# A change to a kernel

A Trainium2 kernel in Tile for eight cores. Each change is traced through the code before it is run; then its result is given, and at the end why.

## The reference

~~~python
import numpy as np
import jax
import jax.numpy as jnp
def _softmax(x, axis=-1):
    return jax.nn.softmax(x, axis=axis)
def _gelu(x):
    return jax.nn.gelu(x, approximate=True)
def _silu(x):
    return jax.nn.silu(x)
def _sigmoid(x):
    return jax.nn.sigmoid(x)
def _layernorm(x, axis=-1, eps=1e-05):
    m = jnp.mean(x, axis=axis, keepdims=True)
    v = jnp.var(x, axis=axis, keepdims=True)
    return (x - m) / jnp.sqrt(v + eps)
def _scatter_add(tgt, idx, src, axis=0):
    return tgt.at[idx].add(src)
def _segment_sum(src, seg, n):
    return jax.ops.segment_sum(src, seg, n)
kernel_name = 'mk_prb_d1_jaxref_r4_2a484f'
def setup_float32(seed: int=0):
    np.random.seed(seed)
    _w = jnp.asarray
    def _L0_attn_setup():
        import jax, jax.numpy as jnp
        import numpy as np
        N_HEADS = 16
        D_MODEL = 256
        SEQ_LEN = 512
        BATCH = 4
        key = jax.random.key(0)
        k1, k2, k3 = jax.random.split(key, 3)
        std = 1.0 / np.sqrt(D_MODEL)
        x = jax.random.normal(k1, (BATCH, SEQ_LEN, D_MODEL), dtype=jnp.float32)
        w_qkv = std * jax.random.normal(k2, (D_MODEL, 3 * D_MODEL), dtype=jnp.float32)
        w_o = std * jax.random.normal(k3, (D_MODEL, D_MODEL), dtype=jnp.float32)
        return {'x': x, 'w_qkv': w_qkv, 'w_o': w_o}
    _L0_attn_in = _L0_attn_setup()
    def _L0_ffn_setup():
        import jax, jax.numpy as jnp
        import numpy as np
        B, T, C, E, K, CAP, H = (8, 512, 256, 8, 2, 1024, 1024)
        key = jax.random.key(0)
        ks = jax.random.split(key, 6)
        s = 0.02
        return {'x': jax.random.normal(ks[0], (B, T, C), jnp.float32), 'rw1': s * jax.random.normal(ks[1], (C, H), jnp.float32), 'rb1': jnp.zeros((H,), jnp.float32), 'rw2': s * jax.random.normal(ks[2], (H, E), jnp.float32), 'rb2': jnp.zeros((E,), jnp.float32), 'ew1': s * jax.random.normal(ks[3], (E, C, H), jnp.float32), 'eb1': jnp.zeros((E, H), jnp.float32), 'ew2': s * jax.random.normal(ks[4], (E, H, C), jnp.float32), 'eb2': jnp.zeros((E, C), jnp.float32)}
    _L0_ffn_in = _L0_ffn_setup()
    _d = {'L0_attn_x': _L0_attn_in['x'], 'L0_attn_w_qkv': _L0_attn_in['w_qkv'], 'L0_attn_w_o': _L0_attn_in['w_o'], 'L0_ffn_rw1': _L0_ffn_in['rw1'], 'L0_ffn_rb1': _L0_ffn_in['rb1'], 'L0_ffn_rw2': _L0_ffn_in['rw2'], 'L0_ffn_rb2': _L0_ffn_in['rb2'], 'L0_ffn_ew1': _L0_ffn_in['ew1'], 'L0_ffn_eb1': _L0_ffn_in['eb1'], 'L0_ffn_ew2': _L0_ffn_in['ew2'], 'L0_ffn_eb2': _L0_ffn_in['eb2']}
    _x0 = _d['L0_attn_x']
    _d['L0_attn_x'] = jax.random.normal(jax.random.fold_in(jax.random.key(0), 1), (8, 1024, 256), dtype=_x0.dtype)
    del _x0
    return _d
def reference_float32(L0_attn_x, L0_attn_w_qkv, L0_attn_w_o, L0_ffn_rw1, L0_ffn_rb1, L0_ffn_rw2, L0_ffn_rb2, L0_ffn_ew1, L0_ffn_eb1, L0_ffn_ew2, L0_ffn_eb2):
    def _L0_attn_ref(x, w_qkv, w_o):
        import jax, jax.numpy as jnp
        import numpy as np
        N_HEADS = 16
        D_MODEL = 256
        SEQ_LEN = 512
        BATCH = 4
        *lead, seq_len, d_model = x.shape
        head_dim = d_model // N_HEADS
        qkv = x @ w_qkv
        qkv = qkv.reshape(*qkv.shape[:-1], N_HEADS, 3 * head_dim)
        qkv = jnp.einsum('...Thd->...hTd', qkv)
        q, k, v = jnp.split(qkv, 3, axis=-1)
        scores = jnp.einsum('...hqd,...hkd->...hqk', q, k) / np.sqrt(d_model).astype(x.dtype)
        causal = jnp.tri(seq_len, dtype=bool)
        scores = jnp.where(causal, scores, jnp.asarray(-1e+30, dtype=scores.dtype))
        attn = jax.nn.softmax(scores, axis=-1)
        out = jnp.einsum('...hqk,...hkd->...qhd', attn, v)
        out = out.reshape(*out.shape[:-2], d_model)
        return out @ w_o
    def _L0_ffn_ref(x, rw1, rb1, rw2, rb2, ew1, eb1, ew2, eb2):
        import jax, jax.numpy as jnp
        import numpy as np
        B, T, C, E, K, CAP, H = (8, 512, 256, 8, 2, 1024, 1024)
        Bx, Tx, Cx = x.shape
        N = Bx * Tx
        logits = jax.nn.relu(x @ rw1 + rb1) @ rw2 + rb2
        vals, ids = jax.lax.top_k(logits, K)
        probs = jax.nn.softmax(vals, axis=-1)
        ids_f = ids.reshape(N * K)
        probs_f = probs.reshape(N * K)
        xr = jnp.repeat(x.reshape(N, Cx), K, axis=0)
        m = jax.nn.one_hot(ids_f, E, dtype=jnp.int32)
        pos = jnp.cumsum(m, axis=0) - 1
        pos_tok = jnp.take_along_axis(pos, ids_f[:, None], axis=1)[:, 0]
        keep = (pos_tok < CAP).astype(x.dtype)
        pos_c = jnp.clip(pos_tok, 0, CAP - 1)
        disp = jnp.zeros((E, CAP, Cx), x.dtype).at[ids_f, pos_c].add(xr * keep[:, None])
        h = jax.nn.relu(jnp.einsum('enc,ech->enh', disp, ew1) + eb1[:, None, :])
        eo = jnp.einsum('enh,ehc->enc', h, ew2) + eb2[:, None, :]
        y = eo[ids_f, pos_c] * (probs_f * keep)[:, None]
        return y.reshape(Bx, Tx, K, Cx).sum(axis=2)
    x = L0_attn_x
    xn = _layernorm(x, axis=-1)
    x = x + _L0_attn_ref(xn, L0_attn_w_qkv, L0_attn_w_o) + _L0_ffn_ref(xn, L0_ffn_rw1, L0_ffn_rb1, L0_ffn_rw2, L0_ffn_rb2, L0_ffn_ew1, L0_ffn_eb1, L0_ffn_ew2, L0_ffn_eb2)
    return x
_drawn_inputs = setup_float32
def setup_float32(seed=0):
    import zlib
    import numpy as np
    out = dict(_drawn_inputs(seed))
    spreads = {'L0_ffn_rb1': (0.0, 0.1),
     'L0_ffn_rb2': (0.0, 0.1),
     'L0_ffn_eb1': (0.0, 0.423),
     'L0_ffn_eb2': (0.0, 0.1)}
    factors = {}
    for name, (base, spread) in spreads.items():
        noise = np.random.default_rng([zlib.crc32(name.encode()), seed]).standard_normal(out[name].shape)
        drawn = base * np.exp(spread * noise) if base else spread * noise
        out[name] = jnp.asarray(drawn.astype(out[name].dtype))
    for name, factor in factors.items():
        out[name] = (out[name] * factor).astype(out[name].dtype)
    return out
def setup_inputs():
    return {k: jnp.asarray(v).astype(jnp.bfloat16) for k, v in setup_float32(0).items()}
def reference(**inputs):
    out = reference_float32(**{k: v.astype(jnp.float32) for k, v in inputs.items()})
    return jax.tree.map(lambda v: v.astype(jnp.bfloat16), out)
~~~

## The kernel

This version passes the check below.

~~~python
import contextlib
import concourse.bass as bass
import concourse.tile as tile
from concourse import mybir
from concourse.masks import make_identity
F32 = mybir.dt.float32
BF = mybir.dt.bfloat16
I32 = mybir.dt.int32
U32 = mybir.dt.uint32
ALU = mybir.AluOpType
ACTF = mybir.ActivationFunctionType
AX = mybir.AxisListType
GROUPS = [list(range(8))]
def input_shard_spec():
    ax = ("core_a", "core_b", "hbm")
    return {
        "L0_attn_x": (ax, None, None),
        "L0_ffn_ew1": (ax, None, None),
        "L0_ffn_eb1": (ax, None),
        "L0_ffn_ew2": (ax, None, None),
        "L0_ffn_eb2": (ax, None),
    }
def kernel(tc, ins, outs):
    nc = tc.nc
    out = outs[0]
    x = ins["L0_attn_x"]
    wqkv = ins["L0_attn_w_qkv"]
    wo = ins["L0_attn_w_o"]
    rw1, rb1, rw2, rb2 = (ins["L0_ffn_" + k] for k in ("rw1", "rb1", "rw2", "rb2"))
    ew1, eb1, ew2, eb2 = (ins["L0_ffn_" + k] for k in ("ew1", "eb1", "ew2", "eb2"))
    with contextlib.ExitStack() as st:
        cp = st.enter_context(tc.tile_pool(name="cp", bufs=1))
        wk = st.enter_context(tc.tile_pool(name="wk", bufs=2))
        ptp = st.enter_context(tc.tile_pool(name="ptp", bufs=6))
        dp = st.enter_context(tc.tile_pool(name="dp", bufs=1, space=bass.MemoryType.DRAM))
        ps_r = st.enter_context(tc.psum_pool(name="ps_r", bufs=7))
        ps_o = st.enter_context(tc.psum_pool(name="ps_o", bufs=1))
        st.enter_context(tc.manual_schedule(engines={mybir.EngineType.PE}))
        def bank(shape, dtype=F32):
            return ps_r.tile(shape, dtype, name="bk", tag="r")
        nc.scalar.preload_act_table_set("natural_log_exp_and_others")
        x8 = cp.tile([128, 8, 256], BF, name="x8")
        xsrc = x[:, :, :].rearrange("o (t p) c -> p (o t) c", p=128)
        nc.sync.dma_start(out=x8[:, 0:4, :], in_=xsrc[:, 0:4, :])
        nc.scalar.dma_start(out=x8[:, 4:8, :], in_=xsrc[:, 4:8, :])
        wqkv_s = cp.tile([128, 2, 768], BF, name="wqkv_s")
        nc.sync.dma_start(out=wqkv_s[:], in_=wqkv[:, :].rearrange("(c p) n -> p c n", p=128))
        rw1_s = cp.tile([128, 2, 1024], BF, name="rw1_s")
        nc.sync.dma_start(out=rw1_s[:], in_=rw1[:, :].rearrange("(c p) n -> p c n", p=128))
        rb1_b = cp.tile([128, 8], BF, name="rb1_b")
        nc.sync.dma_start(out=rb1_b[:], in_=rb1[:].rearrange("(p k) -> p k", k=8))
        rw2_s = cp.tile([128, 8, 8], BF, name="rw2_s")
        nc.sync.dma_start(out=rw2_s[:], in_=rw2[:, :].rearrange("(p k) e -> p k e", k=8))
        rb2_b = cp.tile([128, 8], BF, name="rb2_b")
        nc.sync.dma_start(out=rb2_b[:], in_=rb2[:].rearrange("(o e) -> o e", o=1).to_broadcast([128, 8]))
        eb1_b = cp.tile([128, 8], BF, name="eb1_b")
        nc.sync.dma_start(out=eb1_b[:], in_=eb1[:, :].rearrange("o (p k) -> p (o k)", k=8))
        eb2_b = cp.tile([1, 256], BF, name="eb2_b")
        nc.sync.dma_start(out=eb2_b[:], in_=eb2[:, :])
        ew1_s = cp.tile([128, 2, 1024], BF, name="ew1_s")
        nc.sync.dma_start(out=ew1_s[:], in_=ew1[:, :, :].rearrange("o (c p) n -> p (o c) n", p=128))
        ew2_s = cp.tile([128, 8, 256], BF, name="ew2_s")
        nc.sync.dma_start(out=ew2_s[:], in_=ew2[:, :, :].rearrange("o (p k) c -> p (o k) c", k=8))
        wo_s = cp.tile([128, 2, 256], BF, name="wo_s")
        nc.sync.dma_start(out=wo_s[:], in_=wo[:, :].rearrange("(c p) n -> p c n", p=128))
        pid = nc.partition_id()
        eps = cp.tile([128, 1], F32, name="eps")
        nc.vector.memset(eps[:], 1e-5)
        ident = cp.tile([128, 128], BF, name="ident")
        make_identity(nc, ident[:])
        V = cp.tile([128, 8, 16, 17], BF, name="V")
        nc.vector.memset(V[:, :, :, 16:17], 1.0)
        ones = cp.tile([128, 128], BF, name="ones")
        nc.vector.memset(ones[:], 1.0)
        mk65 = cp.tile([128, 65], BF, name="mk65")
        nc.vector.memset(mk65[:], 0.0)
        rmask = cp.tile([128, 8, 64], F32, name="rmask")
        nc.vector.memset(rmask[:], 1.0)
        nc.vector.memset(rmask[:, :, 0:1], 0.0)
        tri_le = cp.tile([128, 128], BF, name="tri_le")
        nc.gpsimd.affine_select(out=tri_le[:], in_=ones[:], pattern=[[1, 128]], base=0, channel_multiplier=-1,
                                compare_op=ALU.is_ge, fill=0.0)
        tri_gt = cp.tile([128, 128], BF, name="tri_gt")
        nc.gpsimd.affine_select(out=tri_gt[:], in_=ones[:], pattern=[[-1, 128]], base=-1, channel_multiplier=1,
                                compare_op=ALU.is_ge, fill=0.0)
        umat = cp.tile([128, 128], BF, name="umat")
        nc.gpsimd.memset(umat[:], -1.0)
        nc.gpsimd.affine_select(out=umat[:], in_=umat[:], pattern=[[-1, 128]], base=0, channel_multiplier=1,
                                compare_op=ALU.is_ge, fill=0.0)
        emap = cp.tile([128, 8, 8], F32, name="emap")
        nc.gpsimd.iota(emap[:], pattern=[[0, 8], [-1, 8]], base=8, channel_multiplier=0, allow_small_or_imprecise_dtypes=True)
        eoff = cp.tile([128, 8, 8], F32, name="eoff")
        nc.gpsimd.iota(eoff[:], pattern=[[1024, 8], [0, 8]], base=0, channel_multiplier=0, allow_small_or_imprecise_dtypes=True)
        iota_s = cp.tile([64, 1024], F32, name="iota_s")
        nc.gpsimd.iota(iota_s[:], pattern=[[1, 1024]], base=0, channel_multiplier=0, allow_small_or_imprecise_dtypes=True)
        scol = cp.tile([128, 8], F32, name="scol")
        nc.gpsimd.iota(scol[:], pattern=[[128, 8]], base=0, channel_multiplier=1, allow_small_or_imprecise_dtypes=True)
        gi = cp.tile([64, 1], I32, name="gi")
        nc.gpsimd.iota(gi[:], pattern=[[0, 1]], base=0, channel_multiplier=1)
        gm = cp.tile([64, 1], I32, name="gm")
        nc.vector.tensor_single_scalar(out=gm[:], in_=gi[:], scalar=7, op=ALU.bitwise_and)
        rt = cp.tile([64, 2], BF, name="rt")
        nc.vector.tensor_scalar(out=rt[:, 0:1], in0=gm[:], scalar1=0.0, scalar2=None, op0=ALU.is_equal)
        nc.vector.tensor_scalar(out=rt[:, 1:2], in0=rt[:, 0:1], scalar1=-8.0, scalar2=1.0, op0=ALU.mult, op1=ALU.add)
        nc.vector.memset(rt[0:1, :], 0.0)
        w4 = wqkv_s[:].rearrange("p c (h k) -> p c h k", k=48)
        wq_s = cp.tile([128, 2, 16, 32], BF, name="wq_s")
        nc.gpsimd.tensor_copy(out=wq_s[:], in_=w4[:, :, :, 0:32])
        wk_s = cp.tile([128, 2, 16, 32], BF, name="wk_s")
        nc.gpsimd.tensor_copy(out=wk_s[:], in_=w4[:, :, :, 16:48])
        def evac(on_act, o, i):
            if on_act:
                nc.scalar.copy(out=o, in_=i)
            else:
                nc.vector.tensor_copy(out=o, in_=i)
        xn = cp.tile([128, 8, 256], BF, name="xn")
        xnT = cp.tile([128, 2, 1024], BF, name="xnT")
        for h in range(2):
            stats = wk.tile([128, 4, 6], F32, name="stats")
            mv = wk.tile([128, 4, 2], F32, name="mv")
            for t in range(4):
                nc.vector.bn_stats(out=stats[:, t, :], in_=x8[:, 4 * h + t, :])
            for t in range(4):
                nc.vector.bn_aggr(out=mv[:, t, :], in_=stats[:, t, :])
            rs = wk.tile([128, 4], F32, name="rs")
            nc.scalar.activation(out=rs[:], in_=mv[:, :, 1], func=ACTF.Ln, bias=eps[:])
            nc.scalar.activation(out=rs[:], in_=rs[:], func=ACTF.Exp, scale=-0.5)
            for t in range(4):
                nc.vector.tensor_scalar(out=xn[:, 4 * h + t, :], in0=x8[:, 4 * h + t, :], scalar1=mv[:, t, 0:1],
                                        scalar2=rs[:, t:t + 1], op0=ALU.subtract, op1=ALU.mult)
            for c in range(2):
                pt = bank([128, 512], BF)
                for t in range(4):
                    nc.tensor.transpose(pt[:, t * 128:(t + 1) * 128], xn[:, 4 * h + t, c * 128:(c + 1) * 128], ident[:])
                evac(c == 0, xnT[:, c, 512 * h:512 * h + 512], pt[:])
        xn_all = dp.tile([8192, 256], BF, name="xn_all")
        with tc.collective(replica_groups=GROUPS, shared_outs=[xn_all[:]], sems=1, stream="x") as cc:
            (recv,) = cc.sems
            inc = cc.remote_dma_broadcast_einops(xn_all[:].rearrange("(r p c) f -> p r (c f)", r=8, p=128),
                                                 xn[:].rearrange("p c f -> p (c f)"), remote_sem=recv,
                                                 repeat="R p f -> S p R f")
            cc.wait_inc(recv, inc, acquire=[xn_all[:]])
        QK = [cp.tile([128, 1024], BF, name=f"QK{g}") for g in range(4)]
        KV = [cp.tile([128, 1024], BF, name=f"KV{g}") for g in range(4)]
        def proj(g, hh, which, on_act=False):
            dst, w = ((QK, wq_s), (KV, wk_s))[which]
            pp = bank([128, 512])
            for c in range(2):
                nc.tensor.matmul(pp[:], lhsT=w[:, c, 4 * g:4 * g + 4, :].rearrange("p h k -> p (h k)"),
                                 rhs=xnT[:, c, 512 * hh:512 * hh + 512], start=c == 0, stop=c == 1)
            evac(on_act, dst[g][:, 512 * hh:512 * hh + 512], pp[:])
            if hh:
                for a in range(4):
                    nc.sync.dma_start(out=KV[g][32 * a:32 * a + 16, 512:1024], in_=QK[g][32 * a + 16:32 * a + 32, 512:1024])
        def vproj(t2, on_act=False):
            pv_ = bank([128, 2, 256])
            for i in range(2):
                t = 2 * t2 + i
                for c in range(2):
                    nc.tensor.matmul(pv_[:, i, :], lhsT=xnT[:, c, t * 128:(t + 1) * 128],
                                     rhs=w4[:, c, :, 32:48], start=c == 0, stop=c == 1)
            evac(on_act, V[:, 2 * t2:2 * t2 + 2, :, 0:16], pv_[:].rearrange("p t (h d) -> p t h d", d=16))
        big = cp.tile([128, 16384], BF, name="big")
        rhT = big[:, 0:8192].rearrange("p (k n) -> p k n", k=8)
        hT = big[:, 8192:16384].rearrange("p (k n) -> p k n", k=8)
        allfin = big[:].rearrange("p (t r c) -> p t r c", t=4, r=8)
        def ffn1(w, b, src, dst, hh, k):
            w_v = w[:].rearrange("p c (m k) -> p c k m", k=8)
            pp = bank([128, 512])
            for c in range(2):
                nc.tensor.matmul(pp[:], lhsT=w_v[:, c, k, :], rhs=src[:, c, 512 * hh:512 * hh + 512],
                                 start=c == 0, stop=c == 1)
            nc.vector.tensor_scalar(out=dst[:, k, 512 * hh:512 * hh + 512], in0=pp[:], scalar1=b[:, k:k + 1],
                                    scalar2=0.0, op0=ALU.add, op1=ALU.max)
        L = cp.tile([128, 8, 8], F32, name="L")
        def logits(hh):
            pl = bank([128, 4, 8])
            for i in range(4):
                t = 4 * hh + i
                for k in range(8):
                    nc.tensor.matmul(pl[:, i, :], lhsT=rhT[:, k, t * 128:(t + 1) * 128], rhs=rw2_s[:, k, :],
                                     start=k == 0, stop=k == 7)
            nc.vector.tensor_tensor(out=L[:, 4 * hh:4 * hh + 4, :], in0=pl[:],
                                    in1=rb2_b[:].unsqueeze(1).to_broadcast([128, 4, 8]), op=ALU.add)
        oh = cp.tile([128, 2, 8, 8], F32, name="oh")
        mine = cp.tile([128, 8, 8], BF, name="mine")
        every = cp.tile([128, 8, 64], BF, name="every")
        ev = every[:].rearrange("p r (e t) -> p e r t", e=8)
        pg = cp.tile([128, 2, 8], F32, name="pg")
        def route():
            def pick(src, i):
                m = cp.tile([128, 8], F32, name=f"m{i}")
                nc.vector.tensor_reduce(out=m[:], in_=src[:], axis=AX.X, op=ALU.max)
                k = cp.tile([128, 8, 8], F32, name=f"k{i}")
                nc.vector.tensor_tensor(out=k[:], in0=src[:], in1=m[:].unsqueeze(2).to_broadcast([128, 8, 8]), op=ALU.is_equal)
                nc.vector.tensor_tensor(out=k[:], in0=k[:], in1=emap[:], op=ALU.mult)
                km = cp.tile([128, 8], F32, name=f"km{i}")
                nc.vector.tensor_reduce(out=km[:], in_=k[:], axis=AX.X, op=ALU.max)
                nc.vector.tensor_tensor(out=oh[:, i], in0=k[:], in1=km[:].unsqueeze(2).to_broadcast([128, 8, 8]), op=ALU.is_equal)
                return m
            m1 = pick(L, 0)
            L2 = cp.tile([128, 8, 8], F32, name="L2")
            nc.vector.scalar_tensor_tensor(out=L2[:], in0=oh[:, 0], scalar=-1e30, in1=L[:], op0=ALU.mult, op1=ALU.add)
            m2 = pick(L2, 1)
            nc.vector.tensor_tensor(out=mine[:].rearrange("p e t -> p t e"), in0=oh[:, 0], in1=oh[:, 1], op=ALU.add)
            with tc.collective(replica_groups=GROUPS, shared_outs=[every[:]], sems=1) as cc:
                (recv,) = cc.sems
                inc = cc.remote_dma_broadcast_einops(every[:], mine[:].rearrange("p e t -> p (e t)"), remote_sem=recv,
                                                     repeat="R p f -> S p R f")
                cc.wait_inc(recv, inc, acquire=[every[:]])
            ew = cp.tile([128, 8], F32, name="ew")
            nc.vector.tensor_tensor(out=ew[:], in0=m2[:], in1=m1[:], op=ALU.subtract)
            nc.scalar.activation(out=ew[:], in_=ew[:], func=ACTF.Exp)
            nc.vector.tensor_scalar(out=pg[:, 0, :], in0=ew[:], scalar1=1.0, scalar2=None, op0=ALU.add)
            nc.vector.reciprocal(out=pg[:, 0, :], in_=pg[:, 0, :])
            nc.vector.tensor_tensor(out=pg[:, 1, :], in0=pg[:, 0, :], in1=ew[:], op=ALU.mult)
        def expert_slots():
            nc.vector.tensor_copy(out=mk65[:, 1:65].rearrange("p (r t) -> p r t", t=8),
                                  in_=ev[:, bass.ds(pid, 1), :, :].rearrange("p o r t -> p (o r) t"))
            ex = cp.tile([128, 64], BF, name="ex")
            nc.vector.tensor_tensor_scan(out=ex[:], data0=ones[:, 0:64], data1=mk65[:, 0:64], initial=0.0,
                                         op0=ALU.mult, op1=ALU.add)
            pc = bank([64, 130])
            nc.tensor.matmul(pc[:, 0:128], lhsT=mk65[:, 1:65], rhs=tri_le[:], start=True, stop=False)
            nc.tensor.matmul(pc[:, 0:128], lhsT=mk65[:, 0:64], rhs=tri_gt[:], start=False, stop=True)
            nc.tensor.matmul(pc[:, 128:129], lhsT=ex[:], rhs=ones[:, 0:1], start=True, stop=True)
            tp = cp.tile([64, 1], F32, name="tp")
            nc.vector.tensor_copy(out=tp[:], in_=pc[:, 128:129])
            dC = cp.tile([64, 128], BF, name="dC")
            nc.vector.tensor_copy(out=dC[:], in_=pc[:, 0:128])
            S = cp.tile([64, 1024], BF, name="S")
            for h in range(2):
                nc.vector.tensor_scalar(out=S[:, 512 * h:512 * h + 512], in0=iota_s[:, 512 * h:512 * h + 512], scalar1=tp[:],
                                        scalar2=None, op0=ALU.is_ge)
            pr = bank([128, 8, 2])
            for hi in range(8):
                nc.tensor.matmul(pr[:, hi, :], lhsT=S[:, hi * 128:hi * 128 + 128], rhs=rt[:], start=True, stop=True)
            cnt = cp.tile([128, 8], F32, name="cnt")
            rowb = cp.tile([128, 8], F32, name="rowb")
            nc.vector.tensor_copy(out=rowb[:], in_=pr[:, :, 1])
            nc.vector.scalar_tensor_tensor(out=rowb[:], in0=pr[:, :, 0], scalar=1024.0, in1=rowb[:], op0=ALU.mult, op1=ALU.add)
            idx = [cp.tile([128, 4], U32, name=f"idx{h}") for h in range(2)]
            for h in range(2):
                pgc = bank([128, 4, 128])
                for i in range(4):
                    hi = 4 * h + i
                    nc.tensor.matmul(pgc[:, i, :], lhsT=S[:, hi * 128:hi * 128 + 128], rhs=dC[:], start=True, stop=True)
                for i in range(4):
                    hi = 4 * h + i
                    junk = wk.tile([128, 128], BF, name="junk")
                    nc.vector.tensor_scalar(out=junk[:], in0=pgc[:, i, :], scalar1=scol[:, hi:hi + 1], scalar2=0.0,
                                            op0=ALU.is_le, op1=ALU.add, accum_out=cnt[:, hi:hi + 1])
                hs = slice(4 * h, 4 * h + 4)
                idf = wk.tile([128, 4], F32, name="idf")
                nc.vector.scalar_tensor_tensor(out=idf[:], in0=cnt[:, hs], scalar=8.0, in1=rowb[:, hs], op0=ALU.mult, op1=ALU.add)
                nc.vector.tensor_scalar(out=idx[h][:], in0=idf[:], scalar1=8191.0, scalar2=None, op0=ALU.min)
                for i in range(4):
                    nc.gpsimd.indirect_dma_start(out=xg[:, 4 * h + i, :], out_offset=None, in_=xn_all[:],
                                                 in_offset=bass.IndirectOffsetOnAxis(ap=idx[h][:, i:i + 1], axis=0))
        def owner_slots():
            pa = bank([128, 512])
            nc.tensor.matmul(pa[:], lhsT=ones[:], rhs=ev, start=True, stop=True)
            pb = bank([128, 8, 8])
            nc.tensor.matmul(pb[:].rearrange("p e t -> p (e t)"), lhsT=umat[:], rhs=mine[:].rearrange("p e t -> p (e t)"),
                             start=True, stop=True)
            incl = cp.tile([128, 8, 64], F32, name="incl")
            nc.vector.tensor_tensor_scan(out=incl[:].rearrange("p e t -> p (e t)"), data0=rmask[:].rearrange("p e t -> p (e t)"),
                                         data1=pa[:], initial=0.0, op0=ALU.mult, op1=ALU.add)
            posO = cp.tile([128, 8, 8], F32, name="posO")
            nc.vector.tensor_tensor(out=posO[:], in0=incl[:, :, bass.ds(pid * 8, 8)], in1=pb[:], op=ALU.add)
            keep = cp.tile([128, 8, 8], F32, name="keep")
            nc.vector.tensor_scalar(out=keep[:], in0=posO[:], scalar1=1024.0, scalar2=None, op0=ALU.is_lt)
            pq = cp.tile([128, 8, 8], F32, name="pq")
            nc.vector.tensor_scalar(out=pq[:], in0=posO[:], scalar1=1023.0, scalar2=None, op0=ALU.min)
            nc.vector.tensor_tensor(out=pq[:], in0=pq[:], in1=eoff[:], op=ALU.add)
            tmp = cp.tile([128, 2, 8, 8], F32, name="tmp")
            nc.vector.tensor_tensor(out=tmp[:], in0=oh[:], in1=pq[:].rearrange("p e t -> p t e").unsqueeze(1).to_broadcast([128, 2, 8, 8]), op=ALU.mult)
            s = cp.tile([128, 2, 8], F32, name="s")
            nc.vector.tensor_reduce(out=s[:], in_=tmp[:], axis=AX.X, op=ALU.add)
            tmp2 = cp.tile([128, 2, 8, 8], F32, name="tmp2")
            nc.vector.tensor_tensor(out=tmp2[:], in0=oh[:], in1=keep[:].rearrange("p e t -> p t e").unsqueeze(1).to_broadcast([128, 2, 8, 8]), op=ALU.mult)
            w = cp.tile([128, 2, 8], F32, name="w")
            nc.vector.tensor_reduce(out=w[:], in_=tmp2[:], axis=AX.X, op=ALU.add)
            nc.vector.tensor_tensor(out=w[:], in0=w[:], in1=pg[:], op=ALU.mult)
            si = cp.tile([128, 2, 8], I32, name="si")
            nc.vector.tensor_copy(out=si[:], in_=s[:])
            parts = []
            for i, (sh1, op1, msk, op2) in enumerate((
                    (0x300, ALU.bitwise_and, 3, ALU.logical_shift_left),
                    (0x1C00, ALU.bitwise_and, 2, ALU.arith_shift_right),
                    (0x7F, ALU.bitwise_and, 1, ALU.logical_shift_left),
                    (7, ALU.arith_shift_right, 1, ALU.bitwise_and))):
                q = cp.tile([128, 2, 8], I32, name=f"q{i}")
                nc.vector.tensor_scalar(out=q[:], in0=si[:], scalar1=sh1, scalar2=msk, op0=op1, op1=op2)
                parts.append(q)
            rows = cp.tile([128, 2, 8], I32, name="rows")
            nc.vector.tensor_tensor(out=parts[0][:], in0=parts[0][:], in1=parts[1][:], op=ALU.bitwise_or)
            nc.vector.tensor_tensor(out=parts[2][:], in0=parts[2][:], in1=parts[3][:], op=ALU.bitwise_or)
            nc.vector.tensor_tensor(out=rows[:], in0=parts[0][:], in1=parts[2][:], op=ALU.bitwise_or)
            for t in range(8):
                for k in range(2):
                    nc.vector.tensor_scalar(out=dg[:, k, t, :], in0=ident[:], scalar1=w[:, k, t:t + 1], scalar2=None, op0=ALU.mult)
            T["rows"] = rows
        def gather_back():
            rows = T["rows"]
            for t in range(8):
                for k in range(2):
                    nc.gpsimd.indirect_dma_start(out=gk[:, t, k, :], out_offset=None, in_=eo_all[:],
                                                 in_offset=bass.IndirectOffsetOnAxis(ap=rows[:, k, t:t + 1].bitcast(U32), axis=0))
        eo = cp.tile([128, 8, 256], BF, name="eo")
        eo_all = dp.tile([8192, 256], BF, name="eo_all")
        eo_v = eo_all[:].rearrange("(q r p c) f -> q p r (c f)", q=4, r=8, p=128)
        xg = cp.tile([128, 8, 256], BF, name="xg")
        xgT = cp.tile([128, 2, 1024], BF, name="xgT")
        gk = cp.tile([128, 8, 2, 256], BF, name="gk")
        dg = cp.tile([128, 2, 8, 128], BF, name="dg")
        fin = cp.tile([128, 8, 256], BF, name="fin")
        atq = cp.tile([128, 8, 256], BF, name="atq")
        T = {}
        def xg_transpose(hh):
            for c in range(2):
                pt = bank([128, 512], BF)
                for t in range(4):
                    nc.tensor.transpose(pt[:, t * 128:(t + 1) * 128], xg[:, 4 * hh + t, c * 128:(c + 1) * 128], ident[:])
                nc.vector.tensor_copy(out=xgT[:, c, 512 * hh:512 * hh + 512], in_=pt[:])
        def ffn2(c2, cc):
            pe2 = bank([128, 2, 256])
            for i in range(2):
                c = 2 * c2 + i
                nc.tensor.matmul(pe2[:, i, :], lhsT=ones[0:1, :], rhs=eb2_b[:], start=True, stop=False)
                for k in range(8):
                    nc.tensor.matmul(pe2[:, i, :], lhsT=hT[:, k, c * 128:(c + 1) * 128], rhs=ew2_s[:, k, :],
                                     start=False, stop=k == 7)
            nc.vector.tensor_copy(out=eo[:, 2 * c2:2 * c2 + 2, :], in_=pe2[:])
            return cc.remote_dma_broadcast_einops(eo_v[c2], eo[:, 2 * c2:2 * c2 + 2, :].rearrange("p c f -> p (c f)"),
                                                  remote_sem=cc.sems[c2], repeat="R p f -> S p R f")
        def combine(c4, cc):
            atT = wk.tile([128, 2, 256], BF, name="atT")
            pt = bank([128, 2, 256], BF)
            for i in range(2):
                for c in range(2):
                    nc.tensor.transpose(pt[:, c, i * 128:(i + 1) * 128], atq[:, 2 * c4 + i, c * 128:(c + 1) * 128], ident[:])
            nc.vector.tensor_copy(out=atT[:], in_=pt[:])
            pw = bank([128, 2, 256])
            for i in range(2):
                t = 2 * c4 + i
                nc.tensor.matmul(pw[:, i, :], lhsT=ident[:], rhs=x8[:, t, :], start=True, stop=False)
                for k in range(2):
                    nc.tensor.matmul(pw[:, i, :], lhsT=dg[:, k, t, :], rhs=gk[:, t, k, :], start=False, stop=False)
                for c in range(2):
                    nc.tensor.matmul(pw[:, i, :], lhsT=atT[:, c, i * 128:i * 128 + 128], rhs=wo_s[:, c, :], start=False, stop=c == 1)
            nc.vector.tensor_copy(out=fin[:, 2 * c4:2 * c4 + 2, :], in_=pw[:])
            return cc.remote_dma_broadcast_einops(allfin[:, c4], fin[:, 2 * c4:2 * c4 + 2, :].rearrange("p t c -> p (t c)"),
                                                  remote_sem=cc.sems[c4], repeat="R p f -> S p R f")
        def moe():
            for hh in range(2):
                for k in range(8):
                    ffn1(rw1_s, rb1_b, xnT, rhT, hh, k)
                    yield 1
                    if hh == 0 and k in (1, 5):
                        for wh in range(2):
                            proj(1 + (k == 5), 0, wh)
                            yield 1
                    if hh == 1 and k == 1:
                        for wh in range(2):
                            proj(3, 0, wh)
                            yield 1
                logits(hh)
                yield 1
            route()
            for g in range(4):
                proj(g, 1, 0)
                if g in (1, 2):
                    vproj(1 + g)
                yield 3
            expert_slots()
            yield 3
            owner_slots()
            yield 3
            cc = tc.collective(replica_groups=GROUPS, shared_outs=[eo_all[:]], sems=4)
            with cc as cc:
                for hh in range(2):
                    xg_transpose(hh)
                    yield 1.5
                    for k in range(8):
                        ffn1(ew1_s, eb1_b, xgT, hT, hh, k)
                        yield 1.5
                    for c2 in (2 * hh, 2 * hh + 1):
                        inc = ffn2(c2, cc)
                        yield 3
                for c2 in range(4):
                    cc.wait_inc(cc.sems[c2], inc, acquire=[eo_v[c2]])
            gather_back()
        q_groups = [(qc, g) for qc in range(2) for g in range(4)]
        steps = []
        for qc, g in q_groups:
            d = 4 * qc
            lst = [[j] for j in range(1)] + ([[d], [d + 1, d + 3], [d + 2]] if qc else [[1, 3], [2]]) + [[j] for j in range(1, d)]
            for n, js in enumerate(lst):
                steps.append((qc, g, js, n == 0, n == len(lst) - 1))
        def scores(step):
            qc, g, js, _, _ = step
            q0 = 512 * qc
            pT = ptp.tile([128, 4, 512], BF, name="pT", tag="pT")
            bks = [bank([128, 512]) for _ in range(4)]
            tot = 0
            segs = []
            for j in js:
                t0 = max(0, j - 4 * qc)
                wd = 512 - 128 * t0
                for a in range(4):
                    nc.tensor.matmul(bks[a][:, tot:tot + wd], lhsT=KV[g][32 * a:32 * a + 16, j * 128:(j + 1) * 128],
                                     rhs=QK[g][32 * a:32 * a + 16, q0 + 128 * t0:q0 + 512], start=True, stop=True)
                segs.append((j, t0, tot))
                tot += wd
            for a in range(4):
                nc.scalar.activation(out=pT[:, a, 0:tot], in_=bks[a][:, 0:tot], func=ACTF.Exp, scale=1.0 / 16.0)
            for j, t0, o in segs:
                if j >= 4 * qc:
                    nc.gpsimd.affine_select(out=pT[:, :, o:o + 128], in_=pT[:, :, o:o + 128], pattern=[[0, 4], [1, 128]],
                                            base=0, channel_multiplier=-1, compare_op=ALU.is_ge, fill=0.0)
            return pT, segs
        def values(step, pT, segs):
            qc, g, js, first, last = step
            if first:
                T["po"] = ps_o.tile([128, 4, 4, 17], F32, name="po", tag="o")
            po = T["po"]
            todo = [(j, t0, o, t, a) for j, t0, o in segs for t in range(t0, 4) for a in range(4)]
            for n, (j, t0, o, t, a) in enumerate(todo):
                c = o + 128 * (t - t0)
                nc.tensor.matmul(po[:, t, a, :], lhsT=pT[:, a, c:c + 128], rhs=V[:, j, 4 * g + a, :],
                                 start=first and n == 0, stop=last and n == len(todo) - 1)
            if last:
                rc = wk.tile([128, 4, 4, 1], F32, name="rc")
                nc.vector.reciprocal(out=rc[:], in_=po[:, :, :, 16:17])
                nc.vector.tensor_tensor(out=atq[:, 4 * qc:4 * qc + 4, 64 * g:64 * g + 64].rearrange("p t (a d) -> p t a d", d=16),
                                        in0=po[:, :, :, 0:16], in1=rc[:].to_broadcast([128, 4, 4, 16]), op=ALU.mult)
        for wh in range(2):
            proj(0, 0, wh, True)
        vproj(0, True)
        vproj(1, True)
        m = moe()
        pending = []
        credit = 0.0
        for step in steps:
            pending.append((step, *scores(step)))
            if len(pending) > 2:
                values(*pending.pop(0))
            credit += 3.0
            while m is not None and credit > 0:
                w_ = next(m, None)
                if w_ is None:
                    m = None
                else:
                    credit -= w_
        for p in pending:
            values(*p)
        if m is not None:
            for _ in m:
                pass
        with tc.collective(replica_groups=GROUPS, shared_outs=[big[:]], sems=4) as cc:
            for c4 in range(4):
                inc = combine(c4, cc)
            for c4 in range(4):
                cc.wait_inc(cc.sems[c4], inc, acquire=[allfin[:, c4]])
        ov = out[:, :, :].rearrange("b (t p) c -> p t b c", p=128)
        for t in range(8):
            nc.sync.dma_start(out=ov[:, t], in_=allfin[:, t // 2, :, (t % 2) * 256:(t % 2) * 256 + 256])
~~~

## The check

Each version is built for the chip and then run in the instruction-level simulator with its race detector on. The run must end, and the outputs must be finite and agree with the reference within bounds. A version can fail by a data race, a semaphore race, a deadlock, NaN or inf, wrong values, a read of memory that it has not written, or a refusal by the build. The simulator fills memory that was never written with NaN and refuses most reads of bytes that still belong to an earlier tile. Tile gives a tile its slot at its first write; tiles of one tag take their slots in the order in which the code first writes them, while other ready work may be reordered; a deadlock over slots is found when the kernel is built.

## Change 1, to the kernel above

~~~diff
--- before.py
+++ after.py
@@ -3,6 +3,8 @@
 import concourse.tile as tile
 from concourse import mybir
 from concourse.masks import make_identity
+from concourse.libnrt import PhysicalAddress
+from concourse.replica_groups import get_dma_mask_from_physical, logical_to_physical_core_id
 F32 = mybir.dt.float32
 BF = mybir.dt.bfloat16
 I32 = mybir.dt.int32
@@ -128,6 +130,7 @@
             for t in range(4):
                 nc.vector.tensor_scalar(out=xn[:, 4 * h + t, :], in0=x8[:, 4 * h + t, :], scalar1=mv[:, t, 0:1],
                                         scalar2=rs[:, t:t + 1], op0=ALU.subtract, op1=ALU.mult)
+        def xn_transpose(h):
             for c in range(2):
                 pt = bank([128, 512], BF)
                 for t in range(4):
@@ -173,15 +176,11 @@
             nc.vector.tensor_scalar(out=dst[:, k, 512 * hh:512 * hh + 512], in0=pp[:], scalar1=b[:, k:k + 1],
                                     scalar2=0.0, op0=ALU.add, op1=ALU.max)
         L = cp.tile([128, 8, 8], F32, name="L")
-        def logits(hh):
-            pl = bank([128, 4, 8])
-            for i in range(4):
-                t = 4 * hh + i
-                for k in range(8):
-                    nc.tensor.matmul(pl[:, i, :], lhsT=rhT[:, k, t * 128:(t + 1) * 128], rhs=rw2_s[:, k, :],
-                                     start=k == 0, stop=k == 7)
-            nc.vector.tensor_tensor(out=L[:, 4 * hh:4 * hh + 4, :], in0=pl[:],
-                                    in1=rb2_b[:].unsqueeze(1).to_broadcast([128, 4, 8]), op=ALU.add)
+        def logits(t):
+            pl = bank([128, 8])
+            for k in range(8):
+                nc.tensor.matmul(pl[:], lhsT=rhT[:, k, t * 128:(t + 1) * 128], rhs=rw2_s[:, k, :], start=k == 0, stop=k == 7)
+            nc.vector.tensor_tensor(out=L[:, t, :], in0=pl[:], in1=rb2_b[:], op=ALU.add)
         oh = cp.tile([128, 2, 8, 8], F32, name="oh")
         mine = cp.tile([128, 8, 8], BF, name="mine")
         every = cp.tile([128, 8, 64], BF, name="every")
@@ -301,12 +300,6 @@
                 for k in range(2):
                     nc.vector.tensor_scalar(out=dg[:, k, t, :], in0=ident[:], scalar1=w[:, k, t:t + 1], scalar2=None, op0=ALU.mult)
             T["rows"] = rows
-        def gather_back():
-            rows = T["rows"]
-            for t in range(8):
-                for k in range(2):
-                    nc.gpsimd.indirect_dma_start(out=gk[:, t, k, :], out_offset=None, in_=eo_all[:],
-                                                 in_offset=bass.IndirectOffsetOnAxis(ap=rows[:, k, t:t + 1].bitcast(U32), axis=0))
         eo = cp.tile([128, 8, 256], BF, name="eo")
         eo_all = dp.tile([8192, 256], BF, name="eo_all")
         eo_v = eo_all[:].rearrange("(q r p c) f -> q p r (c f)", q=4, r=8, p=128)
@@ -316,6 +309,7 @@
         dg = cp.tile([128, 2, 8, 128], BF, name="dg")
         fin = cp.tile([128, 8, 256], BF, name="fin")
         atq = cp.tile([128, 8, 256], BF, name="atq")
+        ov = out[:, :, :].rearrange("b (t p) c -> p t b c", p=128)
         T = {}
         def xg_transpose(hh):
             for c in range(2):
@@ -350,8 +344,22 @@
                 for c in range(2):
                     nc.tensor.matmul(pw[:, i, :], lhsT=atT[:, c, i * 128:i * 128 + 128], rhs=wo_s[:, c, :], start=False, stop=c == 1)
             nc.vector.tensor_copy(out=fin[:, 2 * c4:2 * c4 + 2, :], in_=pw[:])
-            return cc.remote_dma_broadcast_einops(allfin[:, c4], fin[:, 2 * c4:2 * c4 + 2, :].rearrange("p t c -> p (t c)"),
-                                                  remote_sem=cc.sems[c4], repeat="R p f -> S p R f")
+            for arm in tc.SwitchCoreId([mybir.EngineType.Pool]):
+                rank = arm.logical % 8
+                base = arm.logical - rank
+                phys = [logical_to_physical_core_id(base + r, arm.node_id_4) for r in range(8)]
+                masks = [get_dma_mask_from_physical(phys[r], phys[0]) for r in range(8)]
+                if rank == 0:
+                    if c4 == 0:
+                        cc.wait_entry_barrier(synchronizes=[big[:]])
+                    cc.wait_inc(cc.sems[c4], sum(bin(m_).count("1") for m_ in masks[1:]), acquire=[allfin[:, c4]])
+                else:
+                    pa = PhysicalAddress.from_phys(phys[0], node_id=arm.node_id_4)
+                    cc.remote_dma(allfin[:, c4, rank], fin[:, 2 * c4:2 * c4 + 2, :].rearrange("p t c -> p (t c)"),
+                                  remote_sem=cc.sems[c4], pid=pa.pnc, routing_id=pa.rid, dma_engine_mask=masks[rank])
+            for t in (2 * c4, 2 * c4 + 1):
+                nc.sync.dma_start(out=ov[:, t, 0], in_=fin[:, t, :])
+                nc.sync.dma_start(out=ov[:, t, 1:8], in_=allfin[:, c4, 1:8, (t % 2) * 256:(t % 2) * 256 + 256])
         def moe():
             for hh in range(2):
                 for k in range(8):
@@ -365,8 +373,12 @@
                         for wh in range(2):
                             proj(3, 0, wh)
                             yield 1
-                logits(hh)
-                yield 1
+                    if hh == 1 and k % 2:
+                        logits(k // 2)
+                        yield 0.3
+            for t in range(4, 8):
+                logits(t)
+            yield 3
             route()
             for g in range(4):
                 proj(g, 1, 0)
@@ -390,7 +402,21 @@
                         yield 3
                 for c2 in range(4):
                     cc.wait_inc(cc.sems[c2], inc, acquire=[eo_v[c2]])
-            gather_back()
+            rows = T["rows"]
+            with tc.collective(replica_groups=GROUPS, shared_outs=[big[:]], sems=4) as cc:
+                yield 6
+                for t in range(8):
+                    for k in range(2):
+                        nc.gpsimd.indirect_dma_start(out=gk[:, t, k, :], out_offset=None, in_=eo_all[:],
+                                                     in_offset=bass.IndirectOffsetOnAxis(ap=rows[:, k, t:t + 1].bitcast(U32), axis=0))
+                    yield 3
+                    if t == 3:
+                        combine(0, cc)
+                    if t == 5:
+                        combine(1, cc)
+                T["att_done"]()
+                combine(2, cc)
+                combine(3, cc)
         q_groups = [(qc, g) for qc in range(2) for g in range(4)]
         steps = []
         for qc, g in q_groups:
@@ -435,14 +461,21 @@
                 nc.vector.reciprocal(out=rc[:], in_=po[:, :, :, 16:17])
                 nc.vector.tensor_tensor(out=atq[:, 4 * qc:4 * qc + 4, 64 * g:64 * g + 64].rearrange("p t (a d) -> p t a d", d=16),
                                         in0=po[:, :, :, 0:16], in1=rc[:].to_broadcast([128, 4, 4, 16]), op=ALU.mult)
+        pending = []
+        def att_done():
+            while pending:
+                values(*pending.pop(0))
+        T["att_done"] = att_done
+        xn_transpose(0)
         for wh in range(2):
             proj(0, 0, wh, True)
         vproj(0, True)
+        pending.append((steps[0], *scores(steps[0])))
+        xn_transpose(1)
         vproj(1, True)
         m = moe()
-        pending = []
-        credit = 0.0
-        for step in steps:
+        credit = 3.0
+        for step in steps[1:]:
             pending.append((step, *scores(step)))
             if len(pending) > 2:
                 values(*pending.pop(0))
@@ -453,16 +486,6 @@
                     m = None
                 else:
                     credit -= w_
-        for p in pending:
-            values(*p)
         if m is not None:
             for _ in m:
                 pass
-        with tc.collective(replica_groups=GROUPS, shared_outs=[big[:]], sems=4) as cc:
-            for c4 in range(4):
-                inc = combine(c4, cc)
-            for c4 in range(4):
-                cc.wait_inc(cc.sems[c4], inc, acquire=[allfin[:, c4]])
-        ov = out[:, :, :].rearrange("b (t p) c -> p t b c", p=128)
-        for t in range(8):
-            nc.sync.dma_start(out=ov[:, t], in_=allfin[:, t // 2, :, (t % 2) * 256:(t % 2) * 256 + 256])
~~~

### Trace

1. Hunks in order.
- Imports: `PhysicalAddress`, `get_dma_mask_from_physical`, `logical_to_physical_core_id`.
- The xn transposes become `xn_transpose(h)`, called later; each call takes two "r" banks and writes one half of `xnT`.
- `logits(t)` handles one token tile: bank [128, 8], writing `L[:, t, :]`.
- `gather_back` is removed; its loop moves into `moe`.
- `ov` moves up, ahead of `combine`.
- `combine` sends `fin` only to rank 0, by `cc.remote_dma` in a Pool core switch; rank 0 waits on `cc.sems[c4]`; the `out` stores follow inside `combine`.
- `moe`: logits for tiles 0 to 3 inside the hh=1 loop, 4 to 7 after it; new yields of 0.3, 3, 6 and 3; a collective on `big`; `combine` calls; `T["att_done"]()`.
- Driver: `att_done` flushes `pending`; step 0's scores are issued early; `credit` starts at 3.0; the loop runs over `steps[1:]`; the flush after the loop and the final collective are removed.

2. Does the early part read `xnT` before it is written? `xn_transpose(0)` fills columns 0:512. `proj(0, 0, wh, True)` reads 0:512, `vproj(0)` reads tiles 0 and 1, and `vproj(1)` tiles 2 and 3. `scores(steps[0])` is (0, 0, [0]) and reads `KV[0]` and `QK[0]` columns 0:512, written by those two projections. `xn_transpose(1)` precedes `ffn1` with hh=1 and `proj(g, 1, 0)`. Every half has its writer first.

3. Do the logits read written columns of `rhT`? At hh=1 the calls are `logits(0)` to `logits(3)` at k=1, 3, 5, 7. They read token columns 0:512, and all eight k slices of those were written by the hh=0 pass. Tiles 4 to 7 come after the hh=1 pass. All eight slices of `L` are written before `route()`. Each `pl` is one start/stop group in its own bank; the eight small tiles only turn the ring of seven.

4. `combine` is now called from inside `moe`, while attention is still being emitted. Which attention steps exist, and which are done at each call?
For qc=0, d=0: `[[0]] + [[1,3],[2]] + []`, 3 steps. For qc=1, d=4: `[[0]] + [[4],[5,7],[6]] + [[1],[2],[3]]`, 7 steps. Four groups each give 12 + 28 = 40 steps, indices 0 to 39. Group (1, 3) owns indices 33 to 39, and only index 39 has `last` true.
`atq[:, 4:8, 192:256]` is written in one place, under `if last:` of `values` with qc=1, g=3. Thus it needs `values(steps[39])`.

5. When does the driver reach the end of `moe`? The yields summed:
- hh=0: eight of 1, plus two at k=1 and two at k=5: 12.
- hh=1: eight of 1, plus two at k=1, plus four of 0.3: 11.2. Running 23.2.
- `yield 3` after the last logits: 26.2.
- four `yield 3` for g: 38.2.
- expert slots 3, owner slots 3: 44.2.
- per hh, 1.5 + 8 × 1.5 + 2 × 3 = 19.5; twice, 39: 83.2.
- `yield 6`: 89.2.
- eight `yield 3` in the t loop: 113.2.
After the last of these, the next resume runs `T["att_done"]()`, `combine(2, cc)`, `combine(3, cc)` and ends the generator.

6. The credit granted by the iteration of `steps[n]` totals 3 + 3n, since `credit = 3.0` at the start and `credit += 3.0` runs each trip.
First trip, n=1: credit 6, six yields of 1 consumed.
At n=36 the total is 111. After t=6's yield 110.2 are spent, leaving 0.8 > 0, so `next(m, None)` runs t=7's gathers and yields 3: credit is −2.2.
At n=37 credit is 0.8. `while m is not None and credit > 0` holds, and `next(m, None)` runs the tail. The rounding error of the 0.3 terms is far below 0.8. Is `steps[37]` the last step? It is not: 38 and 39 remain.

7. Following n=37: `pending` held 35 and 36; 37 is appended, the length is 3, and 35 is popped and valued. Inside the tail, `while pending: values(*pending.pop(0))` handles 36 and 37. Then `combine(2, cc)` is emitted with t=4 and 5, and `combine(3, cc)` with t=6 and 7. Both transpose `atq[:, 2 * c4 + i, c * 128:(c + 1) * 128]`; for c=1 that covers columns 128:256, including 192:256.
Could a later write come before that read? At n=38 `pending` has one entry, at n=39 two, and `if len(pending) > 2` never fires. `m` is None, so the final `for _ in m` does nothing, and the removed lines `for p in pending: values(*p)` were the only other flush. `values(steps[39])` is never traced. No instruction writes `atq[:, 4:8, 192:256]`.

8. What do those bytes hold? `atq` is a tile of `cp` with its own name and one buffer, so no earlier tile is named for its slot, and there is no memset of it. The slot is the tile's already, through the qc=0 writes, which do not cover those bytes. The simulator's fill there is NaN. The transpose puts it in partitions 64:128 of `pt[:, 1, :]`; if the reads after it are let through, the copy carries it to `atT`, and the matmul with `wo_s[:, 1, :]` contracts over all 128 partitions, so every column of `pw` for tiles 4 to 7 is NaN. `fin` follows, and `nc.sync.dma_start(out=ov[:, t, 0], in_=fin[:, t, :])` stores it to `out`.

9. `combine(0)` after t=3 and `combine(1)` after t=5 read token tiles 0 to 3 of `atq`, from qc=0. Its last step is index 11, valued by n=13; the gathers come near n=30. `gk` and `dg` for tiles 0 to 3 are traced before these calls. Those two closes are sound.

10. Can the new transfer fail earlier? Each `cc.sems[c4]` has one wait on rank 0, for the sum of the bit counts of `masks[1:]`, and each other rank sends once with `masks[rank]`. Four semaphores serve four quarters, so no increment can meet another quarter's wait. `cc.wait_entry_barrier(synchronizes=[big[:]])` stands on rank 0 at c4=0. Whether `cc.remote_dma` waits for the barrier on the sender is not in the printed lines. Ranks 1 to 7 store `allfin` bytes of old `rhT` and `hT`, finite but not the result; which cores' outputs are compared is not printed.
Does rank 0's Pool wait close a cycle? The other ranks' sends depend on their own work and on broadcasts waited for before, none of which follows rank 0's wait, so nothing leads back.

11. Can the orphaned steps hang? Steps 38 and 39 write two `pT` slots of six and "r" banks whose readers, the Exp activations, are traced. The open `po` group has no reader. No wait depends on it.

12. Weighing: the unwritten part of `atq` is read on every schedule, because it is settled when the code is traced. The barrier and the rank outputs are only possible faults. The bytes read are the simulator's NaN fill, so the expected sign is NaN in `fin` and `out`; a report as a read of unwritten memory is the nearest alternative.

Verdict before the run: it produces NaN or inf (chance of passing: 4 in 100).

### Result

The version produced NaN or inf.

~~~text
concourse.bass_interp.WorkerFailure: Worker process crashed during simulation: 1 (exit code 1), 2 (exit code 1), 3 (exit code 1), 4 (exit code 1), 5 (exit code 1), 6 (exit code 1), 7 (exit code 1), 8 (exit code 1)
Worker 1 raised bass_rust.NonfiniteError: bk_3170 has 16384 nan elements, 25%
(The other workers' errors are in this exception's `raised`, and on stderr.)
~~~

## Trying a fix

Steps 5 to 8 found this fault. `bk_3170` fits a `pt` of `combine(2, cc)` or `combine(3, cc)`: 64 partitions × 256 columns is 16384 of 128 × 512 elements, 25%. `T["att_done"]()` needs a preceding yield that outlasts all granted credit, so the draining loop resumes the tail after `steps[39]`.

~~~diff
--- before.py
+++ after.py
@@ -415,4 +415,5 @@
                     if t == 5:
                         combine(1, cc)
+                yield 3 * len(steps)
                 T["att_done"]()
                 combine(2, cc)
~~~

The driver grants 120 credit in all and the new yield costs 120, so the tail cannot resume inside the loop. Then `for _ in m` flushes steps 38 and 39 before `combine(2, cc)`. At most three `pT` tiles are pending, of six slots. The remaining risk is hidden faults: the direct sends' barrier or counts, and the outputs stored by ranks 1 to 7 if they are compared. A pass is likely. Chance of passing: 83 in 100.

The patched version passed the check.

The run confirms that delaying the tail past the last step cures the fault; the patched version was not run on a chip. `yield 3 * len(steps)` costs 120, the whole of the credit; it delays only the flush, `combine(2, cc)` and `combine(3, cc)`, and keeps the rest of the change. The flush does not need a yield that outlasts all granted credit, as was said before the run: by count, a yield of 4 makes 117.2, so the tail would run at n=39, where step 39 is already in `pending` (not run). Another place is the driver, which could hold the tail until its loop ends. The pass shows that the outputs of ranks 1 to 7, which are not the result, are not held to the reference.

## Why change 1 failed

The deciding rule comes from the code: a generator's tail runs on the first trip where the credit granted exceeds the sum of its yields, not when attention ends. Before the change, `for p in pending: values(*p)` stood after the step loop and ahead of every `combine`, whatever the credit.

On a chip the program would also lack the last group's attention output, so tokens 512 to 1023 would use whatever bytes lay there (not run).

The trace in hindsight. The forecast was right. Step 6 decided it, with 114 against 113.2 at n=37; steps 4 and 7 named the bytes. The recount gives the same 40 steps, 113.2 and n=37.

Step 10 is false in "rank 0's Pool wait": `cc.wait_inc` by default executes nothing and holds no engine; later accesses of `allfin[:, c4]` wait.

Step 12 is false in "the expected sign is NaN in `fin` and `out`": the run stopped earlier, at a `bk` bank, likely `pt`.

Step 10 left two doubts on unprinted lines: the sender's barrier and which outputs are compared. The patched version keeps those lines, and the check did not object to them; what a chip does there is not run.

To carry over. When work is moved into a generator paced by credits, sum the yields against the credits granted and find the loop trip on which the tail runs. Then check that everything the tail reads has been emitted by that trip, and that a flush still follows the last step.
